# A change to a kernel

A Trainium2 kernel in raw Bass. Each change is traced through the code before it is run; then its result is given, and at the end why.

## The inputs

From the reference program:

~~~python
kernel_name = 'mk_adj_ffn_d1_adj_256_28a5c7'
~~~

The reference program's inputs, by name, type and shape:

~~~text
x: float32 [128, 128, 256]
adj: float32 [128, 128, 128]
L0_gnn_epsilon: float32 []
L0_gnn_W1: float32 [256, 1024]
L0_gnn_b1: float32 [1024]
L0_gnn_rms_weight: float32 [1024]
L0_gnn_W2: float32 [1024, 256]
L0_gnn_b2: float32 [256]
L0_ffn_router_w: float32 [8, 256]
L0_ffn_w1: float32 [8, 256, 256]
L0_ffn_b1: float32 [8, 256]
L0_ffn_w2: float32 [8, 256, 256]
L0_ffn_b2: float32 [8, 256]
~~~

## The kernel

This version passes the check below. Parts that the changes do not touch are left out, as marked.

~~~python
from contextlib import ExitStack
import concourse.bass as bass
from concourse import mybir
F32 = mybir.dt.float32
F32R = mybir.dt.float32r
U32 = mybir.dt.uint32
I32 = mybir.dt.int32
ALU = mybir.AluOpType
ACT = mybir.ActivationFunctionType
AX_X = mybir.AxisListType.X
P = 128
LN_EPS = 1e-5
RMS_EPS = 1e-6
MASKED = -3.0e38
CHUNK_GROUPS = (6, 6, 6, 6, 6, 2)
BS = 256
SCATTER_GROUPS = 3
TAIL_BLOCKS = 8
GATHER_LAG = 6
RES_AHEAD = 4
FREE = 2
class Plan:
    def __init__(self, NG, NE, GB):
        self.NG = NG
        self.chunks = []
        g = n = 0
        for ng in CHUNK_GROUPS:
            nb = ng * GB * P * 2 // BS + NE - 1
            self.chunks.append((g, ng, n, nb))
            g, n = g + ng, n + nb
        assert g == NG
        self.blocks = n
        self.nb_max = max(c[3] for c in self.chunks)
        self.nt_max = max(c[1] for c in self.chunks) * GB
        self.chunk_of = [c for c, (_, _, _, nb) in enumerate(self.chunks) for _ in range(nb)]
        self.chunk_of_group = [c for c, (_, ng, _, _) in enumerate(self.chunks) for _ in range(ng)]
        self.route, self.scatter, self.avail = {}, {}, []
        free = 0
        for c, (g0, ng, _, _) in enumerate(self.chunks):
            last = g0 + ng - 1
            self.route[last + 1] = c
            it = max(last + 2, free)
            for k in range(0, ng, SCATTER_GROUPS):
                self.scatter[it] = list(range(g0 + k, min(g0 + k + SCATTER_GROUPS, g0 + ng)))
                it += 1
            free = it
            self.avail.append(it + (c == 0))
        self.run, self.it_of = {}, [0] * n
        n, it = 0, 0
        while n < self.blocks:
            ready = sum(c[3] for c, a in zip(self.chunks, self.avail) if a <= it)
            left = ready - n
            later = [a for a in self.avail if a > it]
            if it > NG:
                k = min(left, TAIL_BLOCKS)
            elif later:
                room = [1 if i < NG else FREE for i in range(it, later[0])]
                k = -(-left * room[0] // sum(room))
            else:
                k = left
            self.run[it] = list(range(n, n + k))
            for m in range(n, n + k):
                self.it_of[m] = it
            n, it = n + k, it + 1
        self.front, self.after, self.rest = {}, {}, []
        self.combine, self.res_first, self.res_after = {}, {}, {}
        self.store_after, self.store_end = {}, {}
        last_of = [n0 + nb - 1 for _, _, n0, nb in self.chunks]
        g = 0
        for it in range(NG + 1):
# ... lines 71 to 77 left out
            for k, n in enumerate(blocks[1:]):
                now = -(-len(u) // (len(blocks) - 1 - k))
                self.after[n], u = u[:now], u[now:]
            self.store_end[it] = [g]
# ... lines 82 to 109 left out
    def row_of(self, n):
        _, _, n0, nb = self.chunks[self.chunk_of[n]]
        k = n - n0
        even = (nb + 1 - n0 % 2) // 2
        if n % 2 == 0:
            return n0 + (k // 2 if n0 % 2 == 0 else (k - 1) // 2)
        return n0 + even + (k // 2 if n0 % 2 else (k - 1) // 2)
    def halves(self, c):
        _, _, n0, nb = self.chunks[c]
        return (nb + 1 - n0 % 2) // 2
    def at(self, table, it):
        return table.get(it, [])
    def late_out(self, it):
        before = self.at(self.run, it - 1)
        return before[-1] if before and it <= self.NG else None
    def turned_first(self, it):
        return [m for m in self.at(self.run, it)
                if m < 2 or self.avail[self.chunk_of[m]] > self.it_of[m - 2]]
    def turned_after(self, n):
        m = n + 2
        return m if m < self.blocks and self.avail[self.chunk_of[m]] <= self.it_of[n] else None
    def turned_in(self, m):
        return self.it_of[m] if m in self.turned_first(self.it_of[m]) else self.it_of[m - 2]
    def rows_first(self, it):
        return [m for m in range(self.blocks) if self.avail[self.chunk_of[m]] == it
                and (m < 2 or self.turned_in(m - 2) < it)]
    def rows_after(self, m):
        k = m + 2
        return k if k < self.blocks and self.avail[self.chunk_of[k]] <= self.turned_in(m) else None
    def first_weights(self, it):
        return [m for m in range(self.blocks) if self.avail[self.chunk_of[m]] == it
                and (m < 2 or self.it_of[m - 2] < it)]
    def first_weights_after(self, n):
        k = n + 2
        return k if k < self.blocks and self.avail[self.chunk_of[k]] <= self.it_of[n] else None
    def out_in(self, n):
        it = self.it_of[n]
        if self.at(self.run, it)[-1] == n:
            if it < self.NG:
                return it + 1
            return self.it_of[n + 1] if n + 1 < self.blocks else it
        return it
    def second_weights(self, it):
        return [m for m in range(self.blocks) if self.avail[self.chunk_of[m]] == it
                and (m < 2 or self.out_in(m - 2) < it)]
    def second_weights_after(self, n):
        k = n + 2
        return k if k < self.blocks and self.avail[self.chunk_of[k]] <= self.out_in(n) else None
    def outs_after(self, n):
        it = self.it_of[n]
        o = []
        if n > 0 and self.out_in(n - 1) == it and self.late_out(it) != n - 1:
            o.append(n - 1)
        if n == self.blocks - 1:
            o.append(n)
        return o
def gnn_moe_kernel(nc, x, adj, eps, W1, b1, rms_w, W2, b2, router_w, w1, eb1, w2, eb2, out):
    NB, N, D = x.shape
    H = W1.shape[1]
    NE = router_w.shape[0]
    GB = 4
    T = GB * N
    NG = NB // GB
    KC = D // P
    NJ = H // P
    NA = 3
    BT = BS // P
    assert (N, D, T, KC, BT) == (P, 256, 512, 2, 2)
    plan = Plan(NG, NE, GB)
    NBLK, NTM, NBM = plan.blocks, plan.nt_max, plan.nb_max
    ROWS_MAX = NBM * BS
    EXPERT_MAX = -(-NTM * P // BS)
    xs_dram = [nc.dram_tensor(f"xs{i}", [ROWS_MAX, D], F32, kind="Internal").ap() for i in range(2)]
    ys_dram = [nc.dram_tensor(f"ys{i}", [ROWS_MAX, D], F32, kind="Internal").ap() for i in range(2)]
    x2_dram = nc.dram_tensor("x2d", [NG, P, GB * D], F32, kind="Internal").ap()
    xn2_dram = nc.dram_tensor("xn2d", [NG, P, GB * D], F32, kind="Internal").ap()
    w1_dram = nc.dram_tensor("w1d", [NE, P, 2 * KC * D], F32, kind="Internal").ap()
    w2_dram = nc.dram_tensor("w2d", [NE, P, 2 * KC * D], F32, kind="Internal").ap()
    b2_dram = nc.dram_tensor("b2d", [NE, P, D], F32, kind="Internal").ap()
    with ExitStack() as ctx:
        def sb(name, shape, dt=F32):
            return ctx.enter_context(nc.sbuf_tensor(name, shape, dt))
        W1_hi, W1_lo = sb("W1_hi", [P, KC, H], F32R), sb("W1_lo", [P, KC, H], F32R)
        W2_hi, W2_lo = sb("W2_hi", [P, NJ, D], F32R), sb("W2_lo", [P, NJ, D], F32R)
        G_hi, G_lo = sb("G_hi", [P, 3, P], F32R), sb("G_lo", [P, 3, P], F32R)
        ident = sb("ident", [P, P])
        ones = sb("ones", [P, P])
        before = sb("before", [P, P], F32R)
        ones_r = sb("ones_r", [P, P], F32R)
        eps_ident = sb("eps_ident", [P, P])
        eps_col = sb("eps_col", [P, 1])
        neg_half = sb("neg_half", [P, GB])
        rev = sb("rev", [P, NE])
        chunk_tiles = sorted({c[1] * GB for c in plan.chunks})
        first_tile = {nt: sb(f"first_tile{nt}", [P, NE, nt]) for nt in chunk_tiles}
        first_expert = sb("first_expert", [P, NE])
        slots_no = sb("slots_no", [P, NBM])
        ROWS = 2 * NJ + 2 * KC * NE
        cols = sb("cols", [P, ROWS])
        b1_col = cols[:, 0:NJ]
        rms_w_col = cols[:, NJ:2 * NJ]
        eb1_col = cols[:, 2 * NJ:2 * NJ + KC * NE]
        wr = cols[:, 2 * NJ + KC * NE:ROWS].rearrange("p (k e) -> p k e", k=KC)
        b2_row = sb("b2_row", [P, D])
        c2_col = sb("c2_col", [P, KC])
        s0_col = sb("s0_col", [P, 1])
        bb = sb("bb", [P, NJ + 1])
        x_in = sb("x_in", [P, 3, GB, D])
        adj_in = sb("adj_in", [P, 2, GB, N])
        xn = sb("xn", [P, GB, D])
        quad = xn[:, :, :].rearrange("p b d -> p (b d)").rearrange("p (k t) -> p k t", k=KC)
        adjT = sb("adjT", [P, GB, N])
        agg = sb("agg", [P, KC, T])
        agg_hi, agg_lo = sb("agg_hi", [P, KC, T], F32R), sb("agg_lo", [P, KC, T], F32R)
        y = sb("y", [P, NA, T])
        act_hi, act_lo = sb("act_hi", [P, NA, T], F32R), sb("act_lo", [P, NA, T], F32R)
        rb = sb("rb", [P, T])
        diag = sb("diag", [P, GB, N])
        x2 = sb("x2", [P, GB, D])
        xn2 = sb("xn2", [P, GB, D])
        xT = agg
        gram = rb[:, 0:3 * P]
        rows = diag[0:ROWS, 0, :]
        stats = sb("stats", [P, 2, GB, 6])
        mean_var = sb("mean_var", [P, 2, GB, 2])
        var_eps = sb("var_eps", [P, 2, GB])
        rstd = sb("rstd", [P, 2, GB])
        ms = sb("ms", [P, 2, GB])
        rrms = sb("rrms", [P, GB])
        up = sb("up", [P, GB])
        down = sb("down", [P, GB])
        xb = sb("xb", [P, 2, BT, D])
        zeros = xb[:, 0, 0, :]
        bT_hi, bT_lo = sb("bT_hi", [P, 2, KC, BS], F32R), sb("bT_lo", [P, 2, KC, BS], F32R)
        gelu = sb("gelu", [P, KC, BS])
        gelu_hi, gelu_lo = sb("gelu_hi", [P, 2, KC, BS], F32R), sb("gelu_lo", [P, 2, KC, BS], F32R)
        w1_in, w2_in = sb("w1_in", [P, 2, 2, KC, D], F32R), sb("w2_in", [P, 2, 2, KC, D], F32R)
        b2_in = sb("b2_in", [P, 2, D])
        b1_of = sb("b1_of", [P, KC, NBLK])
        late = sb("late", [P, 10240])
        xst = late[:, 0:3072].rearrange("p (s b d) -> p s b d", s=3, b=GB)
        yg = late[:, 3072:5120].rearrange("p (s k d) -> p s k d", s=4, k=2)
        res = late[:, 6144:10240].rearrange("p (s b d) -> p s b d", s=4, b=GB)
        yb = late[:, 5120:6144].rearrange("p (s t d) -> p s t d", s=2, t=BT)
        W1_stage = late[:, 0:2048].rearrange("p (k h) -> p k h", k=KC)
        W2_stage = late[:, 2048:4096].rearrange("p (j d) -> p j d", j=NJ)
        W1T = late[:, 4096:6144].rearrange("p (j d) -> p j d", j=NJ)
        eb2_stage = late[:, 6144:8192].rearrange("p (e d) -> p e d", e=NE)
        ew_stage = late[:, 0:2048].rearrange("p (s w f) -> p s w f", s=2, w=2)
        lg = sb("lg", [P, NTM, NE])
        eq = sb("eq", [P, NTM, NE])
        masked = sb("masked", [P, NTM, NE])
        top = sb("top", [P, 2, NTM])
        pick = sb("pick", [P, 2, NTM])
        hot = sb("hot", [P, 2, NTM, NE])
        both = sb("both", [P, NE, NTM], F32R)
        gap = sb("gap", [P, NTM])
        half_tanh = sb("half_tanh", [P, NTM])
        weight = sb("weight", [P, 2, NG * GB])
        ranks_all = sb("ranks", [P, 2 * NE * NTM])
        upto_all = sb("upto", [P, NE * NTM])
        place = sb("place", [P, NE, NTM])
        more = sb("more", [P, NE, EXPERT_MAX])
        size = sb("size", [P, NE])
        end = sb("end", [P, NE])
        base = sb("base", [P, NE])
        slot_f = sb("slot_f", [P, NTM, 2])
        slot = sb("slot", [P, 3, NTM, 2], U32)
        ended = sb("ended", [P, NBM, NE])
        of_expert = sb("of_expert", [P, NBM, NE])
        expert_f = sb("expert_f", [P, 3, NBM])
        fresh_f = sb("fresh_f", [1, NBM])
        load_f = sb("load_f", [1, NBM])
        load_no = sb("load_no", [1, NBLK], I32)
        def bank(name):
            return ctx.enter_context(nc.psum_tensor(name, [P, 512], F32))
        A = [bank("A0"), bank("A1")]
        O = [bank("O0"), bank("O1")]
        X = [bank("X0"), bank("X1")]
        F = [bank("F0"), bank("F1")]
        S = {}
        def sem(name):
            S[name] = ctx.enter_context(nc.semaphore("s_" + name))
        for name in ["xl0", "xl1", "xl2", "adj0", "adj1", "small", "W1", "W2", "eb2", "eb_out", "ew0", "ew1", "ew_out0", "ew_out1", "zero",
                     "res_out", "norm_out", "stg0", "stg1", "stg2", "sc0", "sc1", "sc2", "rows0", "rows1",
                     "w1_0", "w1_1", "w2_0", "w2_1", "b2_0", "b2_1", "b2_row", "ys0", "ys1", "res0", "res1", "res2", "res3",
                     "yg0", "yg1", "yg2", "yg3", "out0", "out1", "out2", "out3"]:
            sem(name)
        for name in ["const", "turn", "setup", "hid", "prj", "adjT", "xT", "logit", "agg", "V", "ss", "rms", "rank",
                     "bH", "bY", "bT"]:
            sem(name)
        for name in ["rb", "adj_sb", "silu", "act_hi", "xT_sb", "agg_hi", "agg_sb", "gelu", "gelu_hi", "bT_hi", "tanh",
                     "W_hi", "W1T_a"]:
            sem(name)
        for name in ["ones", "cols", "gram", "W_lo", "W1T_v", "epsI", "diag", "x2", "st1", "ag1", "ve1", "st2n", "ag2", "ve2", "updown", "res",
                     "xn", "xn2", "y", "act_lo", "agg_lo", "P", "ms1", "ms2",
                     "lg", "ra", "rc", "gelu_lo", "bT_lo", "yb", "part", "part2", "sum"]:
            sem(name)
        for name in ["pow1", "pow2", "powr", "xb", "eps"]:
            sem(name)
        CONST = 9 + 2 * len(chunk_tiles)
        RA, RA_GAP = 13, 11
        RC, RC_SLOT = 31, 20
        SMALL = 16 * 6
        def J(g, j):
            return g * NJ + j + 1
        def K(g, c):
            return g * KC + c + 1
        def uses(k, ring):
            return k // ring + 1
        def scattered(c):
            last = plan.chunks[c][0] + plan.chunks[c][1]
            return [16 * 2 * GB * len([g for g in range(last) if g % 3 == s]) for s in range(3)]
        def block_rows(dram, n):
            c = plan.chunk_of[n]
            k = plan.row_of(n) - plan.chunks[c][2]
            return dram[c % 2][k * BS:(k + 1) * BS, :].rearrange("(p t) d -> p t d", p=P)
        def burst(it):
            return len(plan.at(plan.run, it)) >= 4
        def out_bank(n):
            it = plan.out_in(n)
            last = plan.at(plan.run, min(it, NG))[-1]
            return (last - n) % 2
        block = ctx.enter_context(nc.Block())
        @block.sync
        def _(sp):
            def load_x(g):
                sp.dma_start(x_in[:, g % 3, :, :], x[g * GB:(g + 1) * GB, :, :].rearrange("b n d -> n b d")).then_inc(S[f"xl{g % 3}"], 16)
            def load_adj(g):
                sp.dma_start(adj_in[:, g % 2, :, :], adj[g * GB:(g + 1) * GB, :, :].rearrange("b n m -> n b m")).then_inc(S[f"adj{g % 2}"], 16)
            def chunk_rows(n):
                for s, v in enumerate(scattered(plan.chunk_of[n])):
                    sp.wait_ge(S[f"sc{s}"], v)
            def load_rows(n):
                if n >= 2:
                    sp.wait_ge(S["bT"], n - 1)
                sp.dma_start(xb[:, n % 2, :, :], block_rows(xs_dram, n)).then_inc(S[f"rows{n % 2}"], 16)
            known = {}
            def know(n):
                if n is None or n in known:
                    return
                c = plan.chunk_of[n]
                if n < plan.chunks[c][2] + 2:
                    sp.wait_ge(S["rc"], RC * (c + 1))
                v = sp.value_load(load_no[0:1, plan.row_of(n):plan.row_of(n) + 1], min_val=0, max_val=2 * NE - 1)
                known[n] = v % NE, v < NE
            def load_first(n):
                know(n)
                e, new = known[n]
                if n >= 2:
                    sp.wait_ge(S["bH"], n - 1)
                sp.dma_start(w1_in[:, n % 2, :, :, :].rearrange("p s k f -> p (s k f)").bitcast(F32).unsqueeze(1),
                             w1_dram[bass.ds(e, 1), :, :].rearrange("e p f -> p e f"), cond=new).then_inc(S[f"w1_{n % 2}"], 16)
            def load_second(n):
                know(n)
                e, new = known[n]
                if n >= 2:
                    sp.wait_ge(S["bY"], n - 1)
                sp.dma_start(w2_in[:, n % 2, :, :, :].rearrange("p s k f -> p (s k f)").bitcast(F32).unsqueeze(1),
                             w2_dram[bass.ds(e, 1), :, :].rearrange("e p f -> p e f"), cond=new).then_inc(S[f"w2_{n % 2}"], 16)
            def load_bias(n):
                know(n)
                e, new = known[n]
                if n >= 2:
                    sp.wait_ge(S["yb"], n - 1)
                sp.dma_start(b2_in[:, n % 2, :].unsqueeze(1),
                             b2_dram[bass.ds(e, 1), :, :].rearrange("e p f -> p e f"), cond=new).then_inc(S[f"b2_{n % 2}"], 16)
            def store_block(n):
                c = plan.chunk_of[n]
                if c >= 2 and n == plan.chunks[c][2]:
                    g_end = plan.chunks[c - 2][0] + plan.chunks[c - 2][1]
                    sp.wait_ge(S["sum"], g_end * GB)
                sp.wait_ge(S["yb"], n + 1)
                sp.dma_start(block_rows(ys_dram, n), yb[:, n % 2, :, :]).then_inc(S[f"ys{n % 2}"], 16)
                m = plan.second_weights_after(n)
                if m is not None:
                    load_bias(m)
            def after_out(n):
                m = plan.second_weights_after(n)
                if m is not None:
                    load_second(m)
            def after_turn(n):
                m = plan.rows_after(n)
                if m is not None:
                    load_rows(m)
            def load_res(g):
                if g >= 4:
                    sp.wait_ge(S[f"out{g % 4}"], 16 * (g // 4))
                sp.wait_ge(S["res_out"], 16 * (g + 1))
                sp.dma_start(res[:, g % 4, :, :], x2_dram[g].rearrange("p (b d) -> p b d", b=GB)).then_inc(S[f"res{g % 4}"], 16)
            def store_group(g):
                sp.wait_ge(S["sum"], GB * (g + 1))
                sp.dma_start(out[g * GB:(g + 1) * GB, :, :].rearrange("b n d -> n b d"), res[:, g % 4, :, :]).then_inc(S[f"out{g % 4}"], 16)
            load_x(0)
            load_adj(0)
            sp.dma_start(W1_stage, W1.rearrange("(k p) h -> p k h", p=P)).then_inc(S["W1"], 16)
            load_x(1)
            load_adj(1)
            sp.dma_start(b2_row[:, :], b2.partition_broadcast(P)).then_inc(S["b2_row"], 16)
            sp.dma_start(W2_stage, W2.rearrange("(j p) d -> p j d", p=P)).then_inc(S["W2"], 16)
            sp.dma_start(eb2_stage, eb2.rearrange("e d -> (e d)").partition_broadcast(P).rearrange("p (e d) -> p e d", e=NE)).then_inc(S["eb2"], 16)
            sp.wait_ge(S["W_lo"], 1)
            sp.wait_ge(S["turn"], 5)
            def load_expert(e):
                sp.dma_start(ew_stage[:, e % 2, 0, :].rearrange("p (k f) -> p k f", k=KC),
                             w1[e].rearrange("(k p) f -> p k f", p=P)).then_inc(S[f"ew{e % 2}"], 16)
                sp.dma_start(ew_stage[:, e % 2, 1, :].rearrange("p (k f) -> p k f", k=KC),
                             w2[e].rearrange("(k p) f -> p k f", p=P)).then_inc(S[f"ew{e % 2}"], 16)
            def store_expert(e):
                sp.wait_ge(S["part"], 2 * e + 1)
                sp.dma_start(w1_dram[e], w1_in[:, e % 2, :, :, :].rearrange("p s k f -> p (s k f)").bitcast(F32)).then_inc(S[f"ew_out{e % 2}"], 16)
                sp.wait_ge(S["part"], 2 * e + 2)
                sp.dma_start(w2_dram[e], w2_in[:, e % 2, :, :, :].rearrange("p s k f -> p (s k f)").bitcast(F32)).then_inc(S[f"ew_out{e % 2}"], 16)
            sp.wait_ge(S["eb2"], 16)
            sp.dma_start(b2_dram.rearrange("e p d -> p e d"), eb2_stage).then_inc(S["eb_out"], 16)
            for it in range(plan.iterations):
                q = it - 1
                if 0 <= it <= NE // 2:
                    for e in (2 * it - 2, 2 * it - 1):
                        if e >= 0:
                            store_expert(e)
                    for e in (2 * it, 2 * it + 1):
                        if e < NE:
                            load_expert(e)
                if it < 8:
                    if it == 0:
                        sp.wait_ge(S["const"], CONST)
                    a0, a1 = [0, 16, 32, 48, ROWS_MAX // P][it % 4:it % 4 + 2]
                    sp.dma_start(xs_dram[it // 4][a0 * P:a1 * P, :].rearrange("(a p) d -> p a d", p=P),
                                 zeros.unsqueeze(1).broadcast_to([P, a1 - a0, D])).then_inc(S["zero"], 16)
# ... lines 440 to 502 left out
                if g + 4 in plan.res_last:
                    load_res(g + 4)
            for s in range(4):
                sp.wait_ge(S[f"out{s}"], 16 * (NG // 4))
        @block.gpsimd
        def _(pool):
            pool.memset(ident[:, :], 0.0).then_inc(S["const"], 1)
            pool.memset(ones[:, :], 1.0).then_inc(S["const"], 1)
            pool.memset(neg_half[:, :], -0.5).then_inc(S["const"], 1)
            pool.memset(zeros, 0.0).then_inc(S["const"], 1)
            for nt in chunk_tiles:
                pool.memset(first_tile[nt][:, :, :], 1.0).then_inc(S["const"], 1)
            pool.memset(first_expert[:, :], 1.0).then_inc(S["const"], 1)
            pool.iota(rev[:, :], [[-1, NE]], base=NE, channel_multiplier=0, allow_small_or_imprecise_dtypes=True).then_inc(S["const"], 1)
            pool.iota(slots_no[:, :], [[BS, NBM]], base=0, channel_multiplier=0, allow_small_or_imprecise_dtypes=True).then_inc(S["const"], 1)
            pool.wait_ge(S["const"], 7 + len(chunk_tiles))
            pool.affine_select(out=ident[:, :], in_=ident[:, :], compare_op=ALU.not_equal, fill=1.0, base=0,
                               pattern=[[-1, P]], channel_multiplier=1).then_inc(S["const"], 1)
            pool.affine_select(out=diag[:, 1, :], in_=ones[:, :], compare_op=ALU.is_gt, fill=0.0, base=0,
                               pattern=[[1, P]], channel_multiplier=-1).then_inc(S["const"], 1)
            for nt in chunk_tiles:
                pool.memset(first_tile[nt][:, :, 0:1], 0.0).then_inc(S["const"], 1)
            def add_eps(g):
                if g < 2:
                    pool.wait_ge(S["epsI"], 1)
                pool.wait_ge(S[f"adj{g % 2}"], 16 * uses(g, 2))
                pool.tensor_tensor(adj_in[:, g % 2, :, :], adj_in[:, g % 2, :, :],
                                   eps_ident[:, :].unsqueeze(1).broadcast_to([P, GB, N]), ALU.add).then_inc(S["eps"], 1)
            def scatter(g, tiles):
                c = plan.chunk_of_group[g]
                g0 = plan.chunks[c][0]
                if g == g0 and tiles[0] == 0:
                    pool.wait_ge(S["rc"], RC * c + RC_SLOT)
                    if c < 2:
                        pool.wait_ge(S["zero"], 16 * 8)
                    else:
                        pool.wait_ge(S["bT"], plan.chunks[c - 2][2] + plan.chunks[c - 2][3])
                if tiles[0] == 0:
                    pool.wait_ge(S[f"stg{g % 3}"], 16 * uses(g, 3))
                for b in tiles:
                    t = (g - g0) * GB + b
                    for k in range(2):
                        pool.indirect_dma_start(xs_dram[c % 2], bass.IndirectOffsetOnAxis(ap=slot[:, c % 3, t, k:k + 1], axis=0),
                                                xst[:, g % 3, b, :], None).then_inc(S[f"sc{g % 3}"], 16)
            def gather(g):
                c = plan.chunk_of_group[g]
                g0, _, n0, nb = plan.chunks[c]
                if g == g0:
                    for s in range(2):
                        pool.wait_ge(S[f"ys{s}"], 16 * len([n for n in range(n0 + nb) if n % 2 == s]))
                for b in range(GB):
                    u = g * GB + b
                    if u >= 4:
                        pool.wait_ge(S["sum"], u - 3)
                    for k in range(2):
                        pool.indirect_dma_start(yg[:, u % 4, k, :], None, ys_dram[c % 2],
                                                bass.IndirectOffsetOnAxis(ap=slot[:, c % 3, (g - g0) * GB + b, k:k + 1], axis=0)).then_inc(S[f"yg{u % 4}"], 16)
            def body(it):
                q, n = it - 1, it + 1
                if 0 <= q < NG and not burst(q):
                    power_of_sums(q)
                for g, ts in scatter_halves(q)[4 if burst(q) else 0:]:
                    scatter(g, ts)
                if n < NG:
                    if n + 1 < NG:
                        add_eps(n + 1)
                    pool.wait_ge(S["xn"], GB * (n + 1))
                    if n == 0:
                        pool.wait_ge(S["b2_row"], 16)
                    pool.tensor_tensor(x_in[:, n % 3, :, :], x_in[:, n % 3, :, :],
                                       b2_row[:, :].unsqueeze(1).broadcast_to([P, GB, D]), ALU.add).then_inc(S["xb"], 1)
                for g in plan.at(plan.combine, it):
                    gather(g)
                halves = scatter_halves(it)
                if burst(it):
                    for g, ts in halves[:2]:
                        scatter(g, ts)
                if n < NG:
                    pool.wait_ge(S["ms2"], n + 1)
                    pool.tensor_tensor(rrms[:, :], ms[:, 1, :], neg_half[:, :], ALU.pow).then_inc(S["powr"], 1)
                if burst(it):
                    for g, ts in halves[2:4]:
                        scatter(g, ts)
                if n + 1 < NG:
                    power_of_rows(n + 1)
                if 0 <= it < NG and burst(it):
                    power_of_sums(it)
            def scatter_halves(it):
                return [(g, ts) for g in plan.at(plan.scatter, it) for ts in ((0, 1), (2, 3))]
            def power_of_sums(q):
                pool.wait_ge(S["ve2"], q + 1)
                pool.tensor_tensor(rstd[:, 1, :], var_eps[:, 1, :], neg_half[:, :], ALU.pow).then_inc(S["pow2"], 1)
            def power_of_rows(n):
                pool.wait_ge(S["ve1"], n + 1)
                pool.tensor_tensor(rstd[:, 0, :], var_eps[:, 0, :], neg_half[:, :], ALU.pow).then_inc(S["pow1"], 1)
            power_of_rows(0)
            add_eps(0)
            for it in range(-1, plan.iterations):
                body(it)
        @block.scalar
        def _(act):
            act.dma_start(eps_col[:, :], eps.partition_broadcast(P)).then_inc(S["small"], 16)
            act.dma_start(rows[0:NJ], b1.rearrange("(j p) -> j p", p=P)).then_inc(S["small"], 16)
            act.dma_start(rows[NJ:2 * NJ], rms_w.rearrange("(j p) -> j p", p=P)).then_inc(S["small"], 16)
            r0 = 2 * NJ
            act.dma_start(rows[r0:r0 + KC * NE], eb1.rearrange("e (k p) -> (e k) p", p=P)).then_inc(S["small"], 16)
            for kc in range(KC):
                r0 = 2 * NJ + KC * NE + kc * NE
                act.dma_start(rows[r0:r0 + NE], router_w[:, kc * P:(kc + 1) * P]).then_inc(S["small"], 16)
            def turn_high(m):
                act.wait_ge(S["bT"], m + 1)
                act.activation(bT_hi[:, m % 2, :, :].rearrange("p k s -> p (k s)"), F[0][:, :], ACT.Copy).then_inc(S["bT_hi"], 1)
            def split_W(n):
                src, dst = ((W1_stage, W1_hi), (W2_stage, W2_hi))[n]
                act.wait_ge(S[("W1", "W2")[n]], 16)
                act.activation(dst[:, :, :], src, ACT.Copy).then_inc(S["W_hi"], 1)
            def split_expert(e):
                act.wait_ge(S[f"ew{e % 2}"], 32 * (e // 2 + 1))
                if e >= 2:
                    act.wait_ge(S[f"ew_out{e % 2}"], 32 * (e // 2))
                for w, dst in enumerate((w1_in, w2_in)):
                    act.activation(dst[:, e % 2, 0, :, :].rearrange("p k f -> p (k f)"), ew_stage[:, e % 2, w, :], ACT.Copy).then_inc(S["W_hi"], 1)
            def copy_rms(g):
                act.wait_ge(S["rms"], g + 1)
                if g >= 1:
                    act.wait_ge(S["y"], J(g - 1, NJ - 1))
                act.activation(rb[:, :], X[1][:, :], ACT.Copy).then_inc(S["rb"], 1)
            def body(it):
                g, q, n = it, it - 1, it + 1
                gnn, nxt, prv = 0 <= it < NG, n < NG, 0 <= q < NG
                def silu(j):
                    act.wait_ge(S["y"], J(g, j))
                    act.activation(y[:, J(g, j) % NA, :], y[:, J(g, j) % NA, :], ACT.Silu, scale=rms_w_col[:, j:j + 1]).then_inc(S["silu"], 1)
                def high(j):
                    act.wait_ge(S["silu"], J(g, j))
                    if J(g, j) > NA:
                        act.wait_ge(S["prj"], J(g, j) - NA)
                    act.activation(act_hi[:, J(g, j) % NA, :], y[:, J(g, j) % NA, :], ACT.Copy).then_inc(S["act_hi"], 1)
                def copy_agg(c):
                    act.wait_ge(S["agg"], K(n, c))
                    act.activation(agg_hi[:, c, :], X[c][:, :], ACT.Copy).then_inc(S["agg_hi"], 1)
                    act.wait_ge(S["agg_lo"], K(n, c))
                    act.activation(agg[:, c, :], X[c][:, :], ACT.Copy).then_inc(S["agg_sb"], 1)
                def copy_xT(c):
                    act.wait_ge(S["xT"], K(q, c))
                    act.wait_ge(S["P"], K(min(it, NG - 1), KC - 1))
                    if q >= 1:
                        act.wait_ge(S["logit"], q)
                    act.activation(xT[:, c, :], X[1 - c][:, :], ACT.Copy).then_inc(S["xT_sb"], 1)
                if gnn and not burst(g - 1):
                    copy_rms(g)
                if gnn:
                    silu(0)
                    high(0)
                if nxt:
                    act.wait_ge(S["adjT"], n + 1)
                    if n >= 1:
                        act.wait_ge(S["agg"], K(n - 1, KC - 1))
                    act.activation(adjT[:, :, :].rearrange("p b n -> p (b n)"), X[0][:, :], ACT.Copy).then_inc(S["adj_sb"], 1)
                if gnn:
                    silu(1)
                    high(1)
                if prv:
                    copy_xT(0)
                if gnn:
                    silu(2)
                    high(2)
                if gnn:
                    silu(3)
                    high(3)
                if prv:
                    copy_xT(1)
                if gnn:
                    silu(4)
                    high(4)
                    silu(5)
                    high(5)
                if gnn:
                    silu(6)
                    high(6)
                    silu(7)
                    high(7)
                if nxt:
                    for c in range(KC):
                        copy_agg(c)
                for m in plan.turned_first(it):
                    turn_high(m)
                if 0 <= it <= 3:
                    split_expert(2 * it)
                    split_expert(2 * it + 1)
                for k, m in enumerate(plan.at(plan.run, it)):
                    for f in range(KC):
                        act.wait_ge(S["bH"], m + 1)
                        if m >= 1:
                            act.wait_ge(S["gelu_lo"], m)
                        if f == 0 and m == plan.chunks[plan.chunk_of[m]][2]:
                            act.wait_ge(S["rc"], RC * (plan.chunk_of[m] + 1))
                        act.activation(gelu[:, f, :], F[1][:, f * BS:(f + 1) * BS], ACT.Gelu,
                                       bias=b1_of[:, f, plan.row_of(m):plan.row_of(m) + 1]).then_inc(S["gelu"], 1)
                    act.wait_ge(S["gelu"], 2 * m + 2)
                    if m >= 2:
# ... lines 704 to 711 left out
                if c is not None:
                    nt = plan.chunks[c][1] * GB
                    act.wait_ge(S["ra"], RA * c + RA_GAP)
                    act.activation(half_tanh[:, 0:nt], gap[:, 0:nt], ACT.Tanh, scale=0.5).then_inc(S["tanh"], 1)
# ... lines 716 to 725 left out
        def _(dve):
# ... lines 727 to 732 left out
            def turn_low(m):
                dve.wait_ge(S["bT_hi"], m + 1)
                dve.tensor_tensor(bT_lo[:, m % 2, :, :].rearrange("p k s -> p (k s)"), F[0][:, :],
                                  bT_hi[:, m % 2, :, :].rearrange("p k s -> p (k s)").bitcast(F32), ALU.subtract).then_inc(S["bT_lo"], 1)
            def block_out(n, src):
                dve.wait_ge(S["bY"], n + 1)
                dve.wait_ge(S[f"b2_{n % 2}"], 16 * uses(n, 2))
                if n >= 2:
                    dve.wait_ge(S[f"ys{n % 2}"], 16 * (n // 2))
                dve.tensor_tensor(yb[:, n % 2, :, :], src[:, :].rearrange("p (t d) -> p t d", t=BT),
                                  b2_in[:, n % 2, :].unsqueeze(1).broadcast_to([P, BT, D]), ALU.add).then_inc(S["yb"], 1)
            def split_low(e):
                for w, dst in enumerate((w1_in, w2_in)):
                    dve.wait_ge(S["W_hi"], 2 + 2 * e + w + 1)
                    dve.tensor_tensor(dst[:, e % 2, 1, :, :].rearrange("p k f -> p (k f)"), ew_stage[:, e % 2, w, :],
                                      dst[:, e % 2, 0, :, :].rearrange("p k f -> p (k f)").bitcast(F32), ALU.subtract).then_inc(S["part"], 1)
            def combine(u):
                g, b = u // GB, u % GB
                if b == 0:
                    dve.wait_ge(S[f"res{g % 4}"], 16 * uses(g, 4))
                dve.wait_ge(S[f"yg{u % 4}"], 32 * uses(u, 4))
                dve.scalar_tensor_tensor(out=res[:, g % 4, b, :], in0=yg[:, u % 4, 0, :], scalar=weight[:, 0, u:u + 1],
                                         in1=res[:, g % 4, b, :], op0=ALU.mult, op1=ALU.add).then_inc(S["part2"], 1)
                dve.wait_ge(S["part2"], u + 1)
                dve.scalar_tensor_tensor(out=res[:, g % 4, b, :], in0=yg[:, u % 4, 1, :], scalar=weight[:, 1, u:u + 1],
                                         in1=res[:, g % 4, b, :], op0=ALU.mult, op1=ALU.add).then_inc(S["sum"], 1)
            def route(c, part):
                g0, ng, _, _ = plan.chunks[c]
                nt = ng * GB
                ra = S["ra"]
# ... lines 763 to 795 left out
            def place_slots(c, part):
                g0, ng, n0, nb = plan.chunks[c]
                nt = ng * GB
                rc = S["rc"]
# ... lines 800 to 822 left out
                elif part == 3:
                    dve.wait_ge(rc, r0 + 7)
                    dve.tensor_scalar(size[:, :], size[:, :], float(BS), None, ALU.mult).then_inc(rc, 1)
                    dve.wait_ge(rc, r0 + 9)
                    dve.tensor_tensor_scan(end[:, :], ones[:, 0:NE], size[:, :], 0.0, ALU.mult, ALU.add).then_inc(rc, 1)
# ... lines 828 to 839 left out
                elif part == 5:
# ... lines 841 to 843 left out
                    dve.tensor_reduce(slot_f[:, 0:nt, 1], eq[:, 0:nt, :], AX_X, ALU.add).then_inc(rc, 1)
                    dve.tensor_scalar(expert_f[:, 1, 0:nb], expert_f[:, 0, 0:nb], float(NE - 1), None, ALU.min).then_inc(rc, 1)
                    dve.wait_ge(rc, r0 + 18)
                    dve.tensor_copy(slot[:, c % 3, 0:nt, :], slot_f[:, 0:nt, :]).then_inc(rc, 1)
# ... lines 848 to 871 left out
            def row_stats(n):
                dve.wait_ge(S[f"xl{n % 3}"], 16 * uses(n, 3))
                for t in range(GB):
                    dve.bn_stats(stats[:, 0, t, :], x_in[:, n % 3, t, :]).then_inc(S["st1"], 1)
                dve.wait_ge(S["st1"], GB * (n + 1))
                for t in range(GB):
                    dve.bn_aggr(mean_var[:, 0, t, :], stats[:, 0, t, :]).then_inc(S["ag1"], 1)
                dve.wait_ge(S["ag1"], GB * (n + 1))
                dve.tensor_scalar(var_eps[:, 0, :], mean_var[:, 0, :, 1], LN_EPS, None, ALU.add).then_inc(S["ve1"], 1)
            def add_residual(q):
                dve.wait_ge(S["prj"], J(q, NJ - 1))
                dve.wait_ge(S["xb"], q + 1)
                if q >= 1:
                    dve.wait_ge(S["res_out"], 16 * q)
                for h in range(2):
                    dve.tensor_tensor(x2[:, 2 * h:2 * h + 2, :].rearrange("p b d -> p (b d)"), O[h][:, :],
                                      x_in[:, q % 3, 2 * h:2 * h + 2, :].rearrange("p b d -> p (b d)"), ALU.add).then_inc(S["x2"], 1)
            def sum_stats(q):
                for t in range(GB):
                    dve.wait_ge(S["x2"], 2 * q + t // 2 + 1)
                    dve.bn_stats(stats[:, 1, t, :], x2[:, t, :]).then_inc(S["st2n"], 1)
                dve.wait_ge(S["st2n"], GB * (q + 1))
                for t in range(GB):
                    dve.bn_aggr(mean_var[:, 1, t, :], stats[:, 1, t, :]).then_inc(S["ag2"], 1)
                dve.wait_ge(S["ag2"], GB * (q + 1))
                dve.tensor_scalar(var_eps[:, 1, :], mean_var[:, 1, :, 1], LN_EPS, None, ALU.add).then_inc(S["ve2"], 1)
            def square_form(n):
                for c in range(KC):
                    dve.wait_ge(S["V"], K(n, c))
                    dve.wait_ge(S["agg_sb"], K(n, c))
                    dve.scalar_tensor_tensor(out=quad[:, c, :], in0=X[c][:, :], scalar=c2_col[:, c:c + 1], in1=agg[:, c, :],
                                             op0=ALU.add, op1=ALU.mult).then_inc(S["P"], 1)
            def mean_squares(n):
                dve.wait_ge(S["ss"], n + 1)
                dve.tensor_scalar(ms[:, 0, :], X[0][:, 0:GB], 1.0 / H, s0_col[:, 0:1], ALU.mult, ALU.add).then_inc(S["ms1"], 1)
                dve.wait_ge(S["ms1"], n + 1)
                if n >= 1:
                    dve.wait_ge(S["powr"], n)
                dve.tensor_scalar(ms[:, 1, :], ms[:, 0, :], 0.0, RMS_EPS, ALU.max, ALU.add).then_inc(S["ms2"], 1)
            def rms_diagonal(n):
                dve.wait_ge(S["powr"], n + 1)
                if n >= 1:
                    dve.wait_ge(S["rms"], n)
                dve.tensor_tensor(diag[:, :, :], ident[:, :].unsqueeze(1).broadcast_to([P, GB, N]),
                                  rrms[:, :].unsqueeze(2).broadcast_to([P, GB, N]), ALU.mult).then_inc(S["diag"], 1)
            def body(it):
# ... lines 918 to 922 left out
                def scaled(j):
                    dve.wait_ge(S["hid"], J(g, j))
                    if j == 0:
                        dve.wait_ge(S["rb"], g + 1)
                    if J(g, j) > NA:
                        dve.wait_ge(S["act_hi"], J(g, j) - NA)
                        dve.wait_ge(S["act_lo"], J(g, j) - NA)
                    dve.scalar_tensor_tensor(out=y[:, J(g, j) % NA, :], in0=A[j % 2][:, :], scalar=b1_col[:, j:j + 1], in1=rb[:, :],
                                             op0=ALU.add, op1=ALU.mult).then_inc(S["y"], 1)
                def low(j):
                    dve.wait_ge(S["act_hi"], J(g, j))
                    dve.tensor_tensor(act_lo[:, J(g, j) % NA, :], y[:, J(g, j) % NA, :], act_hi[:, J(g, j) % NA, :].bitcast(F32),
                                      ALU.subtract).then_inc(S["act_lo"], 1)
# ... lines 936 to 952 left out
                if prv:
                    dve.wait_ge(S["pow2"], q + 1)
                    if q >= 1:
                        dve.wait_ge(S["norm_out"], 16 * q)
                        dve.wait_ge(S["xT"], K(q - 1, KC - 1))
                    for t in range(GB):
                        dve.tensor_scalar(xn2[:, t, :], x2[:, t, :], mean_var[:, 1, t, 0:1], rstd[:, 1, t:t + 1],
# ... lines 960 to 990 left out
                if prv:
                    c = plan.chunk_of_group[q]
                    t0 = (q - plan.chunks[c][0]) * GB
                    dve.wait_ge(S["logit"], q + 1)
                    dve.tensor_copy(lg[:, t0:t0 + GB, :], X[1][:, 0:GB * NE].rearrange("p (t e) -> p t e", t=GB)).then_inc(S["lg"], 1)
# ... lines 996 to 1064 left out
            def setup_gram():
                dve.wait_ge(S["setup"], 1)
                dve.tensor_copy(gram, X[0][:, 0:3 * P]).then_inc(S["gram"], 1)
                dve.tensor_scalar(c2_col[:, :], X[1][:, 0:KC], 2.0, None, ALU.mult).then_inc(S["gram"], 1)
                dve.tensor_scalar(s0_col[:, :], X[1][:, KC:KC + 1], 1.0 / H, None, ALU.mult).then_inc(S["gram"], 1)
                dve.wait_ge(S["gram"], 1)
                dve.tensor_scalar(gram[:, P:2 * P], gram[:, P:2 * P], 2.0, None, ALU.mult).then_inc(S["gram"], 1)
                dve.wait_ge(S["gram"], 4)
                dve.tensor_copy(G_hi[:, :, :].rearrange("p b d -> p (b d)"), gram).then_inc(S["gram"], 1)
                dve.wait_ge(S["gram"], 5)
                dve.tensor_tensor(G_lo[:, :, :].rearrange("p b d -> p (b d)"), gram,
                                  G_hi[:, :, :].rearrange("p b d -> p (b d)").bitcast(F32), ALU.subtract).then_inc(S["gram"], 1)
            def split_W(n):
                src, hi, lo = ((W1_stage, W1_hi, W1_lo), (W2_stage, W2_hi, W2_lo))[n]
                dve.wait_ge(S["W_hi"], n + 1)
                dve.tensor_tensor(lo[:, :, :], src, hi[:, :, :].bitcast(F32), ALU.subtract).then_inc(S["W_lo"], 1)
# ... lines 1081 to 1097 left out
        def _(pe):
            def three(dst, hi, lo, m_hi, m_lo, start, stop):
                pe.matmul(dst, hi, m_hi, start=start, stop=False, skip_group_check=True)
                pe.matmul(dst, hi, m_lo, start=False, stop=False, skip_group_check=True)
                return pe.matmul(dst, lo, m_hi, start=False, stop=stop, skip_group_check=True)
            def turn(m):
                pe.wait_ge(S[f"rows{m % 2}"], 16 * uses(m, 2))
                if m >= 1:
                    pe.wait_ge(S["bT_lo"], m)
                for c in range(KC):
                    for t in range(BT):
                        mm = pe.transpose(F[0][:, c * BS + t * P:c * BS + (t + 1) * P], xb[:, m % 2, t, c * P:(c + 1) * P], ident[:, :])
                mm.then_inc(S["bT"], 1)
            def block_hidden(m):
# ... lines 1112 to 1118 left out
                for f in range(KC):
                    fs = slice(f * P, (f + 1) * P)
                    for c in range(KC):
                        mm = three(F[1][:, f * BS:(f + 1) * BS], w1_in[:, m % 2, 0, c, fs], w1_in[:, m % 2, 1, c, fs],
                                   bT_hi[:, m % 2, c, :], bT_lo[:, m % 2, c, :], c == 0, c == KC - 1)
                mm.then_inc(S["bH"], 1)
            def block_out(m, dst, first):
                pe.wait_ge(S[f"w2_{m % 2}"], 16 * uses(m, 2))
                pe.wait_ge(S["gelu_lo"], m + 1)
                if not first and m >= 2:
                    pe.wait_ge(S["yb"], m - 1)
                for t in range(BT):
                    ts = slice(t * P, (t + 1) * P)
                    for f in range(KC):
                        mm = three(dst[:, t * D:(t + 1) * D], gelu_hi[:, m % 2, f, ts], gelu_lo[:, m % 2, f, ts],
                                   w2_in[:, m % 2, 0, f, :], w2_in[:, m % 2, 1, f, :], f == 0, f == KC - 1)
                mm.then_inc(S["bY"], 1)
            def body(it):
# ... lines 1137 to 1169 left out
                def adjacency():
                    pe.wait_ge(S["eps"], n + 1)
                    if n >= 1:
                        pe.wait_ge(S["ms1"], n)
                    for b in range(GB):
                        mm = pe.transpose(X[0][:, b * P:(b + 1) * P], adj_in[:, n % 2, b, :], ident[:, :])
                    mm.then_inc(S["adjT"], 1)
                def aggregate(c):
# ... lines 1178 to 1188 left out
                    for b in range(GB):
                        mm = pe.matmul(X[c][:, b * N:(b + 1) * N], xn[:, b, cs], adjT[:, b, :], start=True, stop=True, skip_group_check=True)
                    mm.then_inc(S["agg"], 1)
                def gram_rows(c):
                    if c == 0:
                        pe.wait_ge(S["agg_lo"], K(n, KC - 1))
                        pe.wait_ge(S["agg_sb"], K(n, 0))
                        three(X[0][:, :], G_hi[:, 0, :], G_lo[:, 0, :], agg_hi[:, 0, :], agg_lo[:, 0, :], True, False)
                        mm = three(X[0][:, :], G_hi[:, 1, :], G_lo[:, 1, :], agg_hi[:, 1, :], agg_lo[:, 1, :], False, True)
                    else:
                        pe.wait_ge(S["agg_sb"], K(n, 1))
                        mm = three(X[1][:, :], G_hi[:, 2, :], G_lo[:, 2, :], agg_hi[:, 1, :], agg_lo[:, 1, :], True, True)
                    mm.then_inc(S["V"], 1)
                def sum_squares():
                    pe.wait_ge(S["P"], K(n, KC - 1))
                    for t in range(GB):
                        for c in range(KC):
                            mm = pe.matmul(X[0][:, t:t + 1], quad[:, c, t * P:(t + 1) * P], ones[:, 0:1], start=c == 0, stop=c == KC - 1,
                                           skip_group_check=True)
                    mm.then_inc(S["ss"], 1)
                def tokens(c):
# ... lines 1210 to 1220 left out
                    for t in range(GB):
                        mm = pe.transpose(X[1 - c][:, t * P:(t + 1) * P], xn2[:, t, c * P:(c + 1) * P], ident[:, :])
                    mm.then_inc(S["xT"], 1)
                def logits():
                    pe.wait_ge(S["xT_sb"], K(q, 1))
                    for t in range(GB):
                        for c in range(KC):
                            mm = pe.matmul(X[1][:, t * NE:(t + 1) * NE], xT[:, c, t * P:(t + 1) * P], wr[:, c, :], start=c == 0, stop=c == KC - 1,
                                           skip_group_check=True)
                    mm.then_inc(S["logit"], 1)
                def rms_rows(g):
                    pe.wait_ge(S["diag"], g + 1)
                    placed = plan.route.get(g - 1)
                    if placed is not None and not burst(g - 1):
                        pe.wait_ge(S["rc"], RC * placed + 1)
                    pe.matmul(X[1][:, :], ones[:, :], diag[:, :, :].rearrange("p b n -> p (b n)"), start=True, stop=True).then_inc(S["rms"], 1)
                def count(c):
                    nt = plan.chunks[c][1] * GB
                    pe.wait_ge(S["ra"], RA * (c + 1))
                    if nxt:
                        pe.wait_ge(S["P"], K(n, 1))
                        if burst(it):
                            pe.wait_ge(S["rb"], n + 1)
                    if c == 0:
                        pe.wait_ge(S["ones"], 3)
                    pe.matmul(X[1][:, 0:NE * nt], before[:, :], both[:, :, 0:nt], start=True, stop=True, skip_group_check=True)
                    pe.matmul(X[1][:, NE * nt:2 * NE * nt], ones_r[:, :], both[:, :, 0:nt], start=True, stop=True,
                              skip_group_check=True).then_inc(S["rank"], 1)
# ... lines 1249 to 1342 left out
_INS = ['x', 'adj', 'L0_gnn_epsilon', 'L0_gnn_W1', 'L0_gnn_b1', 'L0_gnn_rms_weight', 'L0_gnn_W2', 'L0_gnn_b2',
        'L0_ffn_router_w', 'L0_ffn_w1', 'L0_ffn_b1', 'L0_ffn_w2', 'L0_ffn_b2']
_OUTS = [((128, 128, 256), 'float32')]
def kernel(**inputs):
# ... lines 1347 to 1352 left out
    for name in _INS:
# ... lines 1354 to 1357 left out
        args.append(nc.dram_tensor(f"in_{name}_dram", a.shape, _mybir.dt.from_np(a.dtype), kind="ExternalInput").ap())
    for i, (shape, dtype) in enumerate(_OUTS):
        dt = _mybir.dt.from_np(_np.dtype(dtype))
        args.append(nc.dram_tensor(f"out_{i}_dram", shape, dt, kind="ExternalOutput").ap())
    gnn_moe_kernel(nc, *args)
    r = _run(nc, [arrays], core_ids=[0])
    got = tuple(r.results[0][f"out_{i}_dram"] for i in range(len(_OUTS)))
    return got[0]
~~~

## The check

Each version is built for the chip and then run in the instruction-level simulator with its race detector on. The run must end, and the outputs must be finite and agree with the reference within bounds. A version can fail by a data race, a semaphore race, a deadlock, NaN or inf, wrong values, a read of memory that it has not written, or a refusal by the build. The simulator fills memory that was never written with NaN and refuses most reads of bytes that still belong to an earlier tile.

## Change 1, to the kernel above

~~~diff
--- before.py
+++ after.py
@@ -12,7 +12,7 @@
 LN_EPS = 1e-5
 RMS_EPS = 1e-6
 MASKED = -3.0e38
-CHUNK_GROUPS = (6, 6, 6, 6, 6, 2)
+CHUNK_GROUPS = (8, 8, 8, 6, 2)
 BS = 256
 SCATTER_GROUPS = 3
 TAIL_BLOCKS = 8
~~~

### Trace

1. The only hunk alters `CHUNK_GROUPS` from five sixes and a two to (8, 8, 8, 6, 2). It changes chunk count, `nb_max`, `nt_max`, `blocks`, the set `chunk_tiles`, every tensor sized by NTM, NBM or NBLK, the `count` output in `X[1]`, the rings `c % 2` (xs/ys) and `c % 3` (slot), and the whole schedule.

2. Shapes. The sum is 32 = NG, so `assert g == NG` holds. With NE = 8, `nb = 4*ng + 7`: 39, 39, 39, 31, 15, starting at blocks 0, 39, 78, 117, 148; NBLK 163 (was 170), NTM 32, NBM 39, `EXPERT_MAX` 16. One expert gets at most 4096 rows, which is 16 blocks.

3. Does `count` still fit a bank? It writes `X[1][:, NE * nt:2 * NE * nt]`, columns 256 to 511. That is exactly 512 fp32, one 2 KiB bank. `ranks_all` holds 512 as well.

4. SBUF bytes per partition. Weights, G and the five squares: 38400; eps, neg_half, rev: 52; first_tile for 8, 24, 32: 2048; first_expert to bb: 1452; x_in to xn2: 65536; statistics: 400; xb to late: 83224; lg to slot: 13664; ended to load_no: 3928. The total is 208704. The Trainium skill gives about 208 KiB usable, so about 4,100 remain; about a hundred small alignments do not plainly consume that.

5. Constants. `chunk_tiles` has three values, CONST = 15. Pool increments 4+3+1+2 = 10 before `7 + len(chunk_tiles)` = 10, then 2+3. Both waits are matched. The zero DMAs split 78 slabs as 0, 16, 32, 48, 78, so all rows are covered.

6. Scatter ring. Chunk 0 scatters [0,1,2], [3,4,5], [6,7] at 9, 10, 11. `scattered(0)` is 384, 384, 256, matching groups by residue. The staging lines that guard slot reuse are left out.

7. Row order. `row_of` for n0 = 39: even n go to 39..57, odd n to 58..77; all 39 rows are distinct. Odd and even n0 both map fully.

8. Schedule by hand. avail = 13, 20, 28, 33, 34. Chunk 0 runs in 13..19 (6,6,6,6,5,5,5), chunk 1 in 20..27 (seven 5s, then 4), chunk 2 in 28..32 (7,7,7,6,12), and the 46 remaining blocks run as 8,8,8,8,8,6 in 33..38. Routes fall at 8, 16, 24, 30, 32; all but the first are bursts, so the `rms_rows` and `count` guards take branches that exist.

9. Reuse of xs: chunk 3 scatters at 31 and waits for `bT` 78, met by 27; chunk 4 at 33 waits for 117, met by 32. Closed by `pool.wait_ge(S["bT"], ...)`.

10. Reuse of ys: is the combine of chunk c-2 finished when chunk c stores its first block? `store_block` waits `S["sum"]` for `g_end * GB`. DVE `block_out(n)` waits `ys{n%2}` for `16 * (n // 2)`, so output n+2 cannot proceed until store n is issued and lands. All tiles of chunk c-2 must hence precede output n0+2 on DVE.

11. Combine rate: through iteration 32 `self.store_end[it] = [g]` names a single group. Under the old plan chunk 0 ended in 14 and chunk 2 began in 21: six iterations for six groups. Chunks 2 and 4 had the same: 27..32 for groups 12..17. That fits exactly.

12. New plan: chunk 0 ends in 19, chunk 2 begins in 28, so 20..27 take eight groups. Chunk 1 ends in 27, but chunk 3 begins in 33: only 28..32, five iterations, for groups 8..15. Groups 13, 14, 15, twelve tiles, remain. Store of block 117 waits for `sum` = 64, while about 52 have happened. DVE output 119 waits for `ys1` = 16*59, which needs store 117. Unless the tail places all twelve tiles ahead of output 119, SP waits on DVE and DVE on SP. SP also issues `load_res` and can be stuck before it. The tail plan (`__init__`) is left out; its old load was 24 tiles of chunk 3 over 31 blocks, suggesting a spread of about one tile per block.

13. Slot ring: chunk 4 places at 33 into `slot[:, 1, 0:8]`, which held groups 8 and 9, gathered at 28 and 29. Groups 13..15 use tiles 20..31, untouched. Chunk 3 at 31 overwrites chunk 0's slots after 27.

14. Weighing: space, bank width and constants close. The fault found is the shortened window between chunk 1's end and chunk 3's first store; it rests on the unseen tail distribution, so it is likely and not certain. Forecast: the run stops in a cycle of SP waiting on `sum` and DVE waiting on `ys1`.

Verdict before the run: it deadlocks (chance of passing: 32 in 100).

### Result

The version deadlocked.

~~~text
DeadlockException: Deadlock detected!
simulate(): machine quiescent with 5 timeline(s) still parked — deadlock:
  Core 0: SP waits for DVE, DVE waits for SP.
  Core 0: SP is stuck at I-5732 (EventSemaphore, just before kernel.py:383): s_sum (Sem207) is 55 and must be >= 64. DVE I-19194 (TensorScalarPtr, kernel.py:757) would add 1, but comes 6 instructions after I-19184, where DVE is stuck; 72 more instructions would add to it.
  Core 0: DVE is stuck at I-19184 (EventSemaphore, just before kernel.py:742): s_b2_1 (Sem130) is 944 and must be >= 960. SP I-5745 (DMACopy, kernel.py:375) would add 16, but comes 3 instructions after I-5732, where SP is stuck; 21 more instructions would add to it.
  Core 0: PL is stuck at I-9180 (RegisterMove, just before kernel.py:558): s_sum (Sem207) is 55 and must be >= 56. DVE I-19194 (TensorScalarPtr, kernel.py:757) would add 1, but comes 6 instructions after I-19184, where DVE is stuck; 72 more instructions would add to it.
  Core 0: PE is stuck at I-31506 (EventSemaphore, just before kernel.py:1100): s_w1_1 (Sem126) is 960 and must be >= 976. SP I-5770 (DMACopy, kernel.py:361) would add 16, but comes 8 instructions after I-5732, where SP is stuck; 20 more instructions would add to it.
  Core 0: ACT is stuck at I-13087 (EventSemaphore, just before kernel.py:700): s_bH (Sem159) is 121 and must be >= 122. PE I-31518 (Matmult, kernel.py:1102) would add 1, but comes 12 instructions after I-31506, where PE is stuck; 41 more instructions would add to it.
~~~

## Trying a fix

Step 12 found this cycle. SP at I-5732 is `store_block(117)`, holding for `s_sum` 64 with 55 reached. DVE's count differs: it wants `s_b2_1` 960, the bias of block 119, which SP issues only after that store. Chunk 3 needs a `ys` buffer that chunk 1's gathers no longer use.

~~~diff
--- before.py
+++ after.py
@@ -181,5 +181,5 @@
     EXPERT_MAX = -(-NTM * P // BS)
     xs_dram = [nc.dram_tensor(f"xs{i}", [ROWS_MAX, D], F32, kind="Internal").ap() for i in range(2)]
-    ys_dram = [nc.dram_tensor(f"ys{i}", [ROWS_MAX, D], F32, kind="Internal").ap() for i in range(2)]
+    ys_dram = [nc.dram_tensor(f"ys{i}", [ROWS_MAX, D], F32, kind="Internal").ap() for i in range(3)]
     x2_dram = nc.dram_tensor("x2d", [NG, P, GB * D], F32, kind="Internal").ap()
     xn2_dram = nc.dram_tensor("xn2d", [NG, P, GB * D], F32, kind="Internal").ap()
@@ -324,5 +324,5 @@
             c = plan.chunk_of[n]
             k = plan.row_of(n) - plan.chunks[c][2]
-            return dram[c % 2][k * BS:(k + 1) * BS, :].rearrange("(p t) d -> p t d", p=P)
+            return dram[c % len(dram)][k * BS:(k + 1) * BS, :].rearrange("(p t) d -> p t d", p=P)
         def burst(it):
             return len(plan.at(plan.run, it)) >= 4
@@ -377,6 +377,6 @@
             def store_block(n):
                 c = plan.chunk_of[n]
-                if c >= 2 and n == plan.chunks[c][2]:
-                    g_end = plan.chunks[c - 2][0] + plan.chunks[c - 2][1]
+                if c >= 3 and n == plan.chunks[c][2]:
+                    g_end = plan.chunks[c - 3][0] + plan.chunks[c - 3][1]
                     sp.wait_ge(S["sum"], g_end * GB)
                 sp.wait_ge(S["yb"], n + 1)
@@ -556,5 +556,5 @@
                         pool.wait_ge(S["sum"], u - 3)
                     for k in range(2):
-                        pool.indirect_dma_start(yg[:, u % 4, k, :], None, ys_dram[c % 2],
+                        pool.indirect_dma_start(yg[:, u % 4, k, :], None, ys_dram[c % len(ys_dram)],
                                                 bass.IndirectOffsetOnAxis(ap=slot[:, c % 3, (g - g0) * GB + b, k:k + 1], axis=0)).then_inc(S[f"yg{u % 4}"], 16)
             def body(it):
~~~

Block 117 then waits only for `sum` 32, already passed at 55. Block 148 waits for 64, nine tiles away with some thirty outputs between, so the left-out tail plan likely reaches it. Reuse stays guarded, because a counted sum follows its gathers. The third buffer costs DRAM only, and `xs_dram` keeps its ring of two. The risk is a second stall in the crowded tail, in the `res` or slot rings that the first one hid. Chance of passing: 78 in 100.

The patched version deadlocked.

~~~text
DeadlockException: Deadlock detected!
simulate(): machine quiescent with 13 timeline(s) still parked — deadlock:
  Core 0: SP waits for an instruction of its own.
  Core 0: SP is stuck at I-7643 (EventSemaphore, just before kernel.py:399): s_out3 (Sem145) is 96 and must be >= 112. SP I-7650 (DMACopy, kernel.py:402) would add 16, but comes 4 instructions after this wait, on the same engine; 1 more instruction would add to it.
  Core 0: ACT is stuck at I-33024 (EventSemaphore, just after kernel.py:705): barrier_Pool_Activation_PE_DVE_SP_release (Sem97) is 0 and must be >= 1. PL I-33033 (EventSemaphore) would add 4, but comes 36 instructions after I-9662, where PL
~~~

### A second try, on top of the first

The first cycle is gone; it had hidden a second one, in the `res` ring. SP now waits inside `load_res` for `s_out3` 112. As 16 * (g // 4), with g % 4 equal to 3, that is group 31. The seventh increment comes from `store_group(27)`, which SP issues only four instructions later, so SP waits for itself. The changed tuple alters the order of loads and stores, likely through the left-out plan lines. The message is cut at PL, so DVE's state is unseen. The repair must put the store of a slot's old group before the load of its new one. Doing so in `load_res` covers all four slots at every call, and `store_group` must then skip a group already stored, as the final waits expect eight stores per slot.

~~~diff
--- before.py
+++ after.py
@@ -393,10 +393,15 @@
                 if m is not None:
                     load_rows(m)
+            stored = set()
             def load_res(g):
                 if g >= 4:
+                    store_group(g - 4)
                     sp.wait_ge(S[f"out{g % 4}"], 16 * (g // 4))
                 sp.wait_ge(S["res_out"], 16 * (g + 1))
                 sp.dma_start(res[:, g % 4, :, :], x2_dram[g].rearrange("p (b d) -> p b d", b=GB)).then_inc(S[f"res{g % 4}"], 16)
             def store_group(g):
+                if g in stored:
+                    return
+                stored.add(g)
                 sp.wait_ge(S["sum"], GB * (g + 1))
                 sp.dma_start(out[g * GB:(g + 1) * GB, :, :].rearrange("b n d -> n b d"), res[:, g % 4, :, :]).then_inc(S[f"out{g % 4}"], 16)
~~~

The store moves ahead of a load that could never have completed before it, so no order that worked is altered. `store_group(27)` needs `sum` 112, and its operands come from earlier loads and gathers; ACT is already at the closing barrier, so DVE has likely got that far. Each group is still stored once, eight per slot. What remains open is a further ordering slip after group 31's load, or a race in the tail that no run has reached. Chance of passing: 86 in 100.

The patched version passed the check.

The run confirms both repairs together on the longer chunks: the third `ys` buffer and the store that `load_res` now issues first. Neither was seen to pass alone, and the patched version was not run on a chip. The patch cures both waits and keeps the tuple; it gives up DRAM for one more buffer. That the tuple reordered loads and stores through the plan remains a guess at left-out lines.

## Why change 1 failed

The deciding rule comes from the code: no wait may depend, in its own queue or through any chain of other engines' waits, on an increment that stands behind that same wait. Before the change, six iterations for six groups let two `ys` buffers suffice; with three, chunk 3's first store waits for `sum` ≥ 32. The second fault has the same rule within SP alone: a slot's store must be issued before the load that waits for it. A chip would hang too.

The trace in hindsight. Steps 10 to 12 decided the first deadlock: five iterations for eight groups before block 117. False in step 14: "DVE waiting on `ys1`". DVE stopped on `b2_1`, 944 of 960, which `block_out` waits for first; step 10 missed that `load_bias(119)` sits behind the same store. The `ys1` wait for 944 is real but comes later. Step 12's "about 52" is the count through iteration 32; at the stop it was 55. The chunk, block and SBUF sums recount correctly. Step 12 rested on the left-out tail plan; the result settles that doubt, since only three of the twelve tiles were combined before output 119. The trace did not follow the four `res` slots to the end of the tail, where the second deadlock lay.

To carry over. When chunk sizes change over a two-buffer ring, count the iterations between one chunk's end and the first store of the chunk two later, against the groups to combine. Then list every load that the storing queue issues behind its reuse wait, and check, in every ring whose stores and loads share one queue, that a slot's store is issued before the load that reuses it.
